# A change to a kernel

A Trainium2 kernel in Tile. Each change is traced through the code before it is run; then its result is given, and at the end why.

## The inputs

From the reference program:

~~~python
kernel_name = 'mk_perceiver_d4_seqx_r4_a4ad10'
~~~

The reference program's inputs, by name, type and shape:

~~~text
x: float32 [2, 256, 256]
ctx_1024: float32 [2, 4096, 256]
L0_xattn_edge_index: int32 [2, 16]
L0_xattn_Wq: float32 [256, 256]
L0_xattn_bq: float32 [256]
L0_xattn_Wk: float32 [256, 256]
L0_xattn_bk: float32 [256]
L0_xattn_Wv: float32 [256, 256]
L0_xattn_bv: float32 [256]
L0_attn_Wq: float32 [256, 256]
L0_attn_bq: float32 [256]
L0_attn_Wk: float32 [256, 256]
L0_attn_bk: float32 [256]
L0_attn_Wv: float32 [256, 256]
L0_attn_bv: float32 [256]
L0_attn_Wo: float32 [256, 256]
L0_attn_bo: float32 [256]
L0_ffn_w_gate: float32 [1024, 256]
L0_ffn_w_up: float32 [1024, 256]
L0_ffn_w_down: float32 [256, 1024]
L1_xattn_Wq: float32 [16, 256, 64]
L1_xattn_bq: float32 [16, 64]
L1_xattn_Wk: float32 [16, 256, 64]
L1_xattn_bk: float32 [16, 64]
L1_xattn_Wv: float32 [16, 256, 64]
L1_xattn_bv: float32 [16, 64]
L1_xattn_Wo: float32 [1024, 256]
L1_xattn_bo: float32 [256]
L1_attn_W_in: float32 [256, 1344]
L1_attn_conv_w: float32 [128, 1, 4]
L1_attn_conv_b: float32 [128]
L1_attn_W_dt: float32 [64, 512]
L1_attn_dt_bias: float32 [512]
L1_attn_A_log: float32 [512, 16]
L1_attn_D: float32 [512]
L1_attn_W_out: float32 [512, 256]
L1_ffn_weight_int8: int8 [256, 256]
L1_ffn_weight_scale: float32 [256, 1]
L1_ffn_bias: float32 [256]
L2_xattn_pe: float32 [512, 64]
L2_xattn_W_in: float32 [256, 256]
L2_xattn_b_in: float32 [256]
L2_xattn_g_ln: float32 [256]
L2_xattn_beta_ln: float32 [256]
L2_xattn_Wp1: float32 [64, 320]
L2_xattn_bp1: float32 [320]
L2_xattn_Wp2: float32 [320, 256]
L2_xattn_bp2: float32 [256]
L2_xattn_a: float32 [1]
L2_xattn_g1: float32 [256]
L2_xattn_be1: float32 [256]
L2_xattn_W1a: float32 [256, 512]
L2_xattn_b1a: float32 [512]
L2_xattn_W1b: float32 [512, 256]
L2_xattn_b1b: float32 [256]
L2_xattn_g2: float32 [256]
L2_xattn_be2: float32 [256]
L2_xattn_W2a: float32 [256, 512]
L2_xattn_b2a: float32 [512]
L2_xattn_W2b: float32 [512, 256]
L2_xattn_b2b: float32 [256]
L2_attn_Wq: float32 [256, 256]
L2_attn_Wk: float32 [256, 256]
L2_attn_Wv: float32 [256, 256]
L2_ffn_norm1_w: float32 [256]
L2_ffn_norm2_w: float32 [256]
L2_ffn_wq: float32 [256, 256]
L2_ffn_wk: float32 [256, 256]
L2_ffn_wv: float32 [256, 256]
L2_ffn_wo: float32 [256, 256]
L2_ffn_router_w: float32 [256, 8]
L2_ffn_sh_gate: float32 [256, 512]
L2_ffn_sh_up: float32 [256, 512]
L2_ffn_sh_down: float32 [512, 256]
L2_ffn_e_gate: float32 [8, 256, 512]
L2_ffn_e_up: float32 [8, 256, 512]
L2_ffn_e_down: float32 [8, 512, 256]
L3_xattn_w_q: float32 [256, 256]
L3_xattn_w_kv: float32 [256, 32]
L3_xattn_w_concat: float32 [256, 256]
L3_attn_gamma: float32 [256]
L3_attn_beta: float32 [256]
L3_attn_Wq: float32 [256, 256]
L3_attn_Wk: float32 [256, 256]
L3_attn_Wv: float32 [256, 256]
L3_attn_Wr: float32 [256, 256]
L3_attn_u_bias: float32 [16, 16]
L3_attn_v_bias: float32 [16, 16]
L3_attn_Wo: float32 [256, 256]
L3_attn_bo: float32 [256]
L3_attn_rel_pos_emb: float32 [2501, 256]
L3_ffn_gate_w: float32 [8, 256]
L3_ffn_gate_b: float32 [8]
L3_ffn_w1: float32 [8, 1024, 256]
L3_ffn_b1: float32 [8, 1024]
L3_ffn_w2: float32 [8, 256, 1024]
L3_ffn_b2: float32 [8, 256]
~~~

## The kernel

This version passes the check below. Parts that the changes do not touch are left out, as marked.

~~~python
from contextlib import ExitStack
from functools import partial
import numpy as np
import concourse.bass as bass
import concourse.tile as tile
from concourse import bass_isa, mybir
from concourse.bass import ds, ts
from concourse.masks import make_identity
F32 = mybir.dt.float32
BF16 = mybir.dt.bfloat16
I8 = mybir.dt.int8
U32 = mybir.dt.uint32
AF = mybir.ActivationFunctionType
ALU = mybir.AluOpType
AX = mybir.AxisListType
PSUM = bass.MemoryType.PSUM
DRAM = bass.MemoryType.DRAM
P = 128
B = 2
L = 256
D = 256
NT = B * L // P
NK = 4096
H = 16
KC = D // P
HK = NK // 2
# ... lines 27 to 46 left out
    both = np.stack([np.cos(ang), np.sin(ang)], 1).astype(np.float32)
# ... lines 48 to 85 left out
def _layout(a):
    f = {}
    ctx = a["ctx_1024"].reshape(B * NK, D)
# ... lines 89 to 144 left out
    cols = {
# ... lines 146 to 172 left out
    rows = {
# ... lines 174 to 182 left out
        at, n = {}, 0
# ... lines 184 to 190 left out
class Perceiver:
    def __init__(self, ctx, tc, dram, col_at, row_at):
        nc = self.nc = tc.nc
        self.tc, self.dram, self.col_at, self.row_at = tc, dram, col_at, row_at
        self.n_evac = 0
        pool = lambda **k: ctx.enter_context(tc.tile_pool(**k))
        self.const = pool(name="const", bufs=1)
        self.xp = pool(name="xp", bufs=2)
        self.wp = pool(name="wp", bufs=4)
        self.sm = pool(name="sm", bufs=4)
        self.ps = pool(name="ps", bufs=3, space=PSUM)
        self.psa = pool(name="psa", bufs=2, space=PSUM)
        self.ident = self.const.tile([P, P], F32, name="ident")
        make_identity(nc, self.ident)
        self.cols = self.const.tile(list(dram["cols"].shape), F32, name="cols")
        nc.sync.dma_start(self.cols, dram["cols"])
    def col(self, name, i=0):
        at, n = self.col_at[name]
        assert i < n
        return self.cols[:, at + i : at + i + 1]
    def colv(self, name):
        at, n = self.col_at[name]
        return self.cols[:, at : at + n]
    def row(self, pool, name):
        at, n = self.row_at[name]
# ... lines 216 to 223 left out
    def bank(self, shape, tag="mm"):
        return self.ps.tile(shape, F32, name=f"ps_{tag}", tag=tag)
    def acc(self, shape):
        return self.psa.tile(shape, F32, name="acc", tag="acc")
    def evac(self, out, in_):
        self.n_evac += 1
        if self.n_evac % 2:
            self.nc.scalar.copy(out, in_)
        else:
            self.nc.vector.tensor_copy(out, in_)
    def mm(self, out, pairs):
        for i, (lhsT, rhs) in enumerate(pairs):
            self.nc.tensor.matmul(out, lhsT, rhs, start=i == 0, stop=i == len(pairs) - 1)
    @staticmethod
    def in_turn(units):
        waiting = None
        for front, back in units:
            got = front()
            if waiting is not None:
                waiting[0](waiting[1])
            waiting = back, got
        waiting[0](waiting[1])
# ... lines 246 to 292 left out
    def linear(self, xT, w, add, out=None):
# ... lines 294 to 299 left out
    def plus_row(self, pool, x, row):
        y = pool.tile([P, NT, D], F32, name="xb", tag="xb")
        for t in range(NT):
            self.nc.gpsimd.tensor_add(y[:, t, :], x[:, t, :], row)
        return y
    def ctx_chunks(self, pool, b):
        out = []
        for c in range(4):
            t = pool.tile([P, KC, 1024], F32, name="ctxT", tag="ctxT")
            self.nc.sync.dma_start(t, self.dram["ctxT"][:, b * 4 + c])
            out.append(t)
        return out
    def ctx_softmax(self, pool, score, scale, shift=None):
        nc = self.nc
        mx = self.sm.tile([P, 8], F32, name="mx", tag="mx")
        halves = []
        for h in range(2):
            s = pool.tile([P, HK], F32, name="S", tag="S")
            for i in range(4):
                j = 4 * h + i
                ps = self.bank([P, 512])
                self.mm(ps, score(j))
                first, op = (scale, ALU.mult) if shift is None else (shift, ALU.add)
                nc.vector.tensor_scalar(
                    s[:, ts(i, 512)], ps, first, None, op, ALU.max, accum_out=mx[:, j : j + 1]
                )
            halves.append(s)
        nm = self.sm.tile([P, 1], F32, name="nm", tag="nm")
        nc.vector.tensor_reduce(nm, mx, AX.X, ALU.max, negate=True)
        k = 1.0
        if shift is not None:
            nc.vector.tensor_scalar_mul(nm, nm, scale)
            k = scale
        sums = self.sm.tile([P, 2], F32, name="sums", tag="sums")
        for h in range(2):
            nc.scalar.activation(halves[h], halves[h], AF.Exp, bias=nm, scale=k, accum_out=sums[:, h : h + 1])
        rec = self.sm.tile([P, 1], F32, name="rec", tag="rec")
        nc.vector.tensor_add(rec, sums[:, 0:1], sums[:, 1:2])
        nc.vector.reciprocal(rec, rec)
        return halves, rec
    def weigh(self, pool, halves, steps):
        nc = self.nc
        prev = None
        for g in range(8):
            ps = self.bank([P, 512], "tr")
            for i in range(4):
                k = 4 * g + i
                nc.tensor.transpose(ps[:, ts(i, P)], halves[k // 16][:, ts(k % 16, P)], self.ident)
            pt = pool.tile([P, 512], F32, name="PT", tag="PT")
            self.evac(pt, ps)
            if prev is not None:
                for i in range(4):
                    steps(4 * (g - 1) + i, prev[:, ts(i, P)])
            prev = pt
        for i in range(4):
            steps(28 + i, prev[:, ts(i, P)])
    def l0_xattn(self, x, cpool):
        nc = self.nc
        with ExitStack() as s:
            pool = s.enter_context(self.tc.tile_pool(name="l0x", bufs=1))
            pt_pool = s.enter_context(self.tc.tile_pool(name="l0x_pt", bufs=4))
            sp = s.enter_context(self.tc.tile_pool(name="l0x_s", bufs=4))
            np_ = s.enter_context(self.tc.tile_pool(name="l0x_c", bufs=4))
            wq, wk = self.weight("l0x_wq"), self.weight("l0x_wk")
            bv = self.row(pool, "l0x_bv")
            xnT = self.to_T(self.layernorm(x))
            qT = pool.tile([P, KC, NT * P], F32, name="qT")
# ... lines 367 to 381 left out
            units = []
            def unit(t, ctx):
                def front():
                    if t % 2 == 0:
                        ctx["T"] = self.ctx_chunks(cpool, t // 2)
                    return self.ctx_softmax(
                        sp,
                        lambda j: [
                            (qkT[:, k, ts(t, P)], ctx["T"][j // 2][:, k, ts(j % 2, 512)]) for k in range(KC)
                        ],
                        1.0 / 16.0,
                        shift=qb[:, t : t + 1],
                    )
                def back(got):
                    halves, rec = got
                    if t % 2 == 0:
                        ctx["rows"] = []
                        for c in range(4):
                            ct = np_.tile([P, 8, D], F32, name="ctx", tag="ctx")
                            nc.sync.dma_start(ct, self.dram["ctx"][:, ds(t // 2 * 32 + c * 8, 8)])
                            ctx["rows"].append(ct)
                    av = self.acc([P, D])
                    self.weigh(
                        pt_pool,
                        halves,
                        lambda k, blk: nc.tensor.matmul(
                            av, blk, ctx["rows"][k // 8][:, k % 8, :], start=k == 0, stop=k == 31
                        ),
                    )
                    nc.vector.tensor_scalar_mul(u[:, t, :], av, rec)
                return front, back
            for b in range(B):
                ctx = {}
                units += [unit(2 * b, ctx), unit(2 * b + 1, ctx)]
            self.in_turn(units)
            wv = self.weight("l0x_wv")
            uT = self.to_T(u, pool, "uT")
            return self.linear(uT, wv, self.plus_row(pool, x, bv))
    def proj_heads(self, pool, name, w, xT, biases=(None,)):
        outs = [pool.tile([P, 4, NT * P], F32, name=f"{name}{i}") for i in range(len(biases))]
        for c in range(4):
            ps = self.bank([P, NT * P])
            self.mm(ps, [(w[:, k, ts(c, P)], xT[:, k, :]) for k in range(KC)])
            for o, bias in zip(outs, biases):
                if bias is None:
                    self.evac(o[:, c, :], ps)
                else:
                    self.nc.vector.tensor_scalar_add(o[:, c, :], ps, self.col(bias, c))
        return outs
    def proj_tokens(self, pool, w, xT, bias=None):
        n = w.shape[2]
        y = pool.tile([P, NT, n], F32, name=f"tok{n}")
        for t in range(NT):
            ps = self.bank([P, n])
            self.mm(ps, [(xT[:, k, ts(t, P)], w[:, k, :]) for k in range(KC)])
            if bias is None:
                self.evac(y[:, t, :], ps)
            else:
                self.nc.vector.tensor_add(y[:, t, :], ps, bias)
        return y
    def rope_heads(self, pool, qk, interleaved):
        nc = self.nc
        tab = pool.tile([P, 2, 2, 8], F32, name="rope")
        nc.sync.dma_start(tab, self.dram["rope"])
        qT = pool.tile([P, 4, NT * P], F32, name="qT")
        kT = pool.tile([P, 4, NT * P], F32, name="kT")
        with self.tc.tile_pool(name="rope", bufs=4) as rp, self.tc.tile_pool(name="rope2", bufs=2) as rp2:
            padded = []
            for t in range(NT):
                v = qk[:, t, :].rearrange("p (h d) -> p h d", d=16)
                pad = rp.tile([P, 2 * H, 32], F32, name="pad")
# ... lines 453 to 460 left out
                shape = [P, 2 * H, 8]
                cos = tab[:, t % 2, 0, :].unsqueeze(1).to_broadcast(shape)
                sin = tab[:, t % 2, 1, :].unsqueeze(1).to_broadcast(shape)
                tmp = [rp2.tile(shape, F32, name=f"rt{i}", tag=f"rt{i}") for i in range(4)]
# ... lines 465 to 470 left out
                padded.append(pad.rearrange("p (s h) d -> p s (h d)", s=2))
            for s, dst in enumerate((qT, kT)):
                for c in range(4):
                    ps = self.bank([P, NT * P], "tr")
                    for t in range(NT):
                        nc.tensor.transpose(ps[:, ts(t, P)], padded[t][:, s, ts(c, P)], self.ident)
                    self.evac(dst[:, c, :], ps)
        return qT, kT
    def self_attention(self, pool, qT, kT, v, scale, extra=None):
        nc = self.nc
        z = pool.tile([P, NT, D], F32, name="z")
        with self.tc.tile_pool(name="sa_p", bufs=4) as sp, self.tc.tile_pool(name="sa_pt", bufs=4) as pp:
            def front(t):
                b = t // 2
                more = extra(t) if extra is not None else None
                nm = self.sm.tile([P, H], F32, name="nmh", tag="nmh")
                sums = self.sm.tile([P, H], F32, name="sumh", tag="sumh")
                halves = []
                for j in range(2):
                    pr = sp.tile([P, HK], F32, name="Pr", tag="Pr")
                    prh = pr.rearrange("p (h k) -> p h k", k=L)
                    for r in range(4):
                        ps = self.bank([P, 2, L])
                        rows = slice(32 * r, 32 * r + 16)
                        for i in range(2):
                            c = 2 * j + i
                            nc.tensor.matmul(
                                ps[:, i, :],
                                qT[rows, c, ts(t, P)],
                                kT[rows, c, ts(b, L)],
                                start=True,
                                stop=True,
                            )
                        src = ps
                        if more is not None:
                            src = prh[:, ds(r, 2, step=4), :]
                            nc.vector.tensor_add(src, ps, more[:, ds(8 * j + r, 2, step=4), :])
                        neg = nm[:, ds(8 * j + r, 2, step=4)]
                        nc.vector.tensor_reduce(neg, src, AX.X, ALU.max, negate=True)
                        nc.vector.tensor_scalar_mul(neg, neg, scale)
                        for i in range(2):
                            h = 8 * j + 4 * i + r
                            nc.scalar.activation(
                                prh[:, 4 * i + r, :],
                                src[:, i, :],
                                AF.Exp,
                                bias=nm[:, h : h + 1],
                                scale=scale,
                                accum_out=sums[:, h : h + 1],
                            )
                    halves.append(pr)
                rec = self.sm.tile([P, H], F32, name="rech", tag="rech")
                nc.vector.reciprocal(rec, sums)
                return halves, rec
            def back(t, got):
                halves, rec = got
                av = self.acc([P, D])
                def step(k, blk):
                    h, kt = divmod(k, 2)
                    nc.tensor.matmul(
                        av[:, ts(h, 16)], blk, v[:, t // 2 * 2 + kt, ts(h, 16)], start=kt == 0, stop=kt == 1
                    )
                self.weigh(pp, halves, step)
                nc.vector.tensor_mul(
                    z[:, t, :].rearrange("p (h d) -> p h d", d=16),
                    av.rearrange("p (h d) -> p h d", d=16),
                    rec.unsqueeze(2).to_broadcast([P, H, 16]),
                )
            self.in_turn([(partial(front, t), partial(back, t)) for t in range(NT)])
        return z
    def l0_attn(self, x):
        with self.tc.tile_pool(name="l0a", bufs=1) as pool:
            wqk, wv, wo = self.weight("l0a_wqk"), self.weight("l0a_wv"), self.weight("l0a_wo")
            bias = self.row(pool, "l0a_b")
            xnT = self.to_T(self.layernorm(x))
            qk = self.proj_tokens(pool, wqk, xnT, bias[:, 0:512])
            v = self.proj_tokens(pool, wv, xnT, bias[:, 512:768])
            qT, kT = self.rope_heads(pool, qk, interleaved=False)
            z = self.self_attention(pool, qT, kT, v, 0.25)
            zT = self.to_T(z, pool, "zT")
            return self.linear(zT, wo, self.plus_row(pool, x, bias[:, 768:1024]))
    def ternary(self, pool, name):
        nc = self.nc
        w = self.weight(name)
        n = w.shape[1] * w.shape[2]
        flat = w.rearrange("p k n -> p (k n)")
        part = self.sm.tile([P, 1], F32, name="part", tag="part")
        nc.vector.tensor_reduce(part, flat, AX.X, ALU.add, apply_absolute_value=True)
        total = self.sm.tile([P, 1], F32, name="total", tag="total")
        nc.gpsimd.partition_all_reduce(total, part, P, bass_isa.ReduceOp.add)
        mean = pool.tile([P, 1], F32, name=f"mean_{name}")
        nc.vector.tensor_scalar(mean, total, 1.0 / (P * n), 1e-5, ALU.mult, ALU.max)
        inv = self.sm.tile([P, 1], F32, name="winv", tag="winv")
        nc.vector.reciprocal(inv, mean)
        nc.vector.tensor_scalar(flat, flat, inv, ROUND, ALU.mult, ALU.add)
        nc.vector.tensor_scalar(flat, flat, ROUND, -1.0, ALU.subtract, ALU.max)
        q = pool.tile(list(w.shape), BF16, name=f"q_{name}")
        nc.vector.tensor_scalar_min(q.rearrange("p k n -> p (k n)"), flat, 1.0)
        return q, mean
    def act_quant(self, x):
        nc = self.nc
        step = self.sm.tile([P, NT], F32, name="step", tag="step")
        nc.vector.tensor_reduce(step, x, AX.X, ALU.max, apply_absolute_value=True)
        nc.vector.tensor_scalar_max(step, step, 1e-5)
        inv = self.sm.tile([P, NT], F32, name="sinv", tag="sinv")
        nc.vector.reciprocal(inv, step)
        nc.vector.tensor_scalar_mul(inv, inv, 127.0)
        nc.vector.tensor_scalar_mul(step, step, 1.0 / 127.0)
        for t in range(NT):
            nc.vector.tensor_scalar(x[:, t, :], x[:, t, :], inv[:, t : t + 1], ROUND, ALU.mult, ALU.add)
            nc.vector.tensor_scalar(x[:, t, :], x[:, t, :], ROUND, -128.0, ALU.subtract, ALU.max)
            nc.vector.tensor_scalar_min(x[:, t, :], x[:, t, :], 127.0)
        return step
    def l0_ffn(self, x):
        nc = self.nc
        with self.tc.tile_pool(name="l0f", bufs=1) as pool, self.tc.tile_pool(name="l0f2", bufs=3) as p2:
            wg, mg = self.ternary(pool, "l0f_wg")
            wu, mu = self.ternary(pool, "l0f_wu")
            wd, md = self.ternary(pool, "l0f_wd")
            xn = self.layernorm(x)
            sx = self.act_quant(xn)
            xT = self.to_T(xn, pool, "xqT", dtype=BF16)
            sg = self.sm.tile([P, NT], F32, name="sg", tag="sg")
            nc.vector.tensor_scalar_mul(sg, sx, mg)
            su = self.sm.tile([P, NT], F32, name="su", tag="su")
            nc.vector.tensor_scalar_mul(su, sx, mu)
            h = pool.tile([P, NT, 1024], F32, name="h")
            for t in range(NT):
                for j in range(2):
                    pg, pu = self.bank([P, 512]), self.bank([P, 512])
                    self.mm(pg, [(xT[:, k, ts(t, P)], wg[:, k, ts(j, 512)]) for k in range(KC)])
                    self.mm(pu, [(xT[:, k, ts(t, P)], wu[:, k, ts(j, 512)]) for k in range(KC)])
                    g = p2.tile([P, 512], F32, name="gate")
                    nc.scalar.activation(g, pg, AF.Silu, scale=sg[:, t : t + 1])
                    nc.vector.scalar_tensor_tensor(
                        h[:, t, ts(j, 512)], pu, su[:, t : t + 1], g, ALU.mult, ALU.mult
                    )
            sh = self.act_quant(h)
            hT = self.to_T(h, pool, "hqT", dtype=BF16)
            sd = self.sm.tile([P, NT], F32, name="sd", tag="sd")
            nc.vector.tensor_scalar_mul(sd, sh, md)
            y = self.xp.tile([P, NT, D], F32, name="xres", tag="xres")
            for t in range(NT):
                ps = self.bank([P, D])
                self.mm(ps, [(hT[:, k, ts(t, P)], wd[:, k, :]) for k in range(8)])
                nc.vector.scalar_tensor_tensor(y[:, t, :], ps, sd[:, t : t + 1], x[:, t, :], ALU.mult, ALU.add)
            return y
    def l1_xattn(self, x, cpool):
        nc = self.nc
# ... lines 620 to 717 stand in the diff
        nc.vector.scalar_tensor_tensor(e, v, -1.0, v, ALU.mult, ALU.max)
        nc.scalar.activation(e, e, AF.Exp, scale=-1.0)
        nc.vector.tensor_scalar_add(q, e, 2.0)
        nc.vector.reciprocal(q, q)
        nc.vector.tensor_mul(e, e, q)
        nc.vector.tensor_mul(q, e, e)
        nc.vector.tensor_scalar_mul(p, q, 1.0 / 15.0)
        for k in range(6, 0, -1):
            nc.vector.scalar_tensor_tensor(p, p, 1.0 / (2 * k + 1), q, ALU.add, ALU.mult)
        nc.vector.scalar_tensor_tensor(p, p, 1.0, e, ALU.add, ALU.mult)
        nc.vector.tensor_scalar_max(v, v, 0.0)
        nc.vector.scalar_tensor_tensor(out, p, 2.0, v, ALU.mult, ALU.add)
    def l1_attn(self, x):
        nc = self.nc
        T = NT * P
        with ExitStack() as s:
            pool = s.enter_context(self.tc.tile_pool(name="l1a", bufs=1))
            p3 = s.enter_context(self.tc.tile_pool(name="l1a3", bufs=3))
            win = pool.tile([P, KC, 1344], F32, name="win")
            nc.sync.dma_start(win, self.dram["l1a_win"])
            wdt = self.weight("l1a_wdt")
            wout = self.weight("l1a_wout")
            mats = {}
            for n in "egfx":
                src = self.dram[f"spread_{n}"]
                mats[n] = pool.tile(list(src.shape), F32, name=f"mat_{n}")
                nc.sync.dma_start(mats[n], src)
            xnT = self.to_T(self.layernorm(x))
            def project(at, n):
                ps = self.bank([n, T])
                self.mm(ps, [(win[:, k, at : at + n], xnT[:, k, :]) for k in range(KC)])
                return ps
            zs = pool.tile([P, 4, T], F32, name="zs")
            for j in range(4):
                nc.scalar.activation(zs[:, j, :], project(j * P, P), AF.Silu)
            xpad = pool.tile([P, B, L + 3], F32, name="xpad")
            nc.gpsimd.memset(xpad[:, :, 0:3], 0.0)
            nc.vector.tensor_copy(xpad[:, :, 3:], project(512, P).rearrange("p (b l) -> p b l", b=B))
            xc = pool.tile([P, B, L], F32, name="xc")
            nc.vector.tensor_scalar_mul(xc, xpad[:, :, 0:L], self.col("conv_w", 0))
            for k in range(1, 4):
                nc.vector.scalar_tensor_tensor(
                    xc, xpad[:, :, k : k + L], self.col("conv_w", k), xc, ALU.mult, ALU.add
                )
            nc.scalar.activation(xc, xc, AF.Silu, bias=self.col("conv_b"))
            bT = pool.tile([P, T], F32, name="bT")
            self.evac(bT, project(640, P))
            cT = pool.tile([P, 4, T], F32, name="cT")
            for j in range(4):
                self.evac(cT[:, j, :], project(768 + j * P, P))
            dtT = pool.tile([64, T], F32, name="dtT")
            self.evac(dtT, project(1280, 64))
            dt2 = self.sm.tile([P, 4], F32, name="dt2", tag="dt2")
            nc.vector.tensor_scalar_mul(dt2, self.colv("dt_bias"), 2.0)
            neg_a = pool.tile([P, 64], F32, name="neg_a")
            nc.scalar.activation(neg_a, self.colv("a_log"), AF.Exp)
# ... lines 774 to 776 left out
            for j in range(4):
# ... lines 778 to 782 left out
                self.evac(xr[:, j, :], ps)
# ... lines 784 to 787 left out
            for g in range(8):
                ps = self.bank([P, T])
                self.mm(ps, [(mats["f"][:, ts(g, P)], bT)])
                self.evac(bg[:, g, :], ps)
            yz = pool.tile([P, 4, T], F32, name="yz")
            for j in range(4):
                ys = self.acc([P, T])
                for i in range(16):
                    pd, px = self.bank([P, T]), self.bank([P, T], "tr")
# ... lines 797 to 800 left out
                    nc.scalar.activation(a, pd, AF.Exp, scale=neg_a[:, n : n + 1])
# ... lines 802 to 804 left out
                    for b in range(B):
                        nc.vector.tensor_tensor_scan(
                            h[:, ts(b, L)], a[:, ts(b, L)], bb[:, ts(b, L)], 0.0, ALU.mult, ALU.add
# ... lines 808 to 812 left out
                nc.vector.scalar_tensor_tensor(
                    yz[:, j, :], xr[:, j, :], self.col("ssm_d", j), ys, ALU.mult, ALU.add
# ... lines 815 to 817 left out
    def l1_ffn(self, x):
        nc = self.nc
        with self.tc.tile_pool(name="l1f", bufs=1) as pool:
            w8 = pool.tile([P, KC, D], I8, name="w8")
            nc.sync.dma_start(w8, self.dram["l1f_w"].bitcast(I8))
            w = pool.tile([P, KC, D], BF16, name="w")
            nc.vector.tensor_copy(w, w8)
            rows = self.row(pool, "l1f")
            xn = self.layernorm(x)
            part = self.sm.tile([P, 1], F32, name="part", tag="part")
            nc.vector.tensor_reduce(part, xn, AX.XY, ALU.max, apply_absolute_value=True)
            step = self.sm.tile([P, 1], F32, name="total", tag="total")
            nc.gpsimd.partition_all_reduce(step, part, P, bass_isa.ReduceOp.max)
            nc.vector.tensor_scalar(step, step, 1.0 / 127.0, 1e-5, ALU.mult, ALU.max)
            inv = self.sm.tile([P, 1], F32, name="winv", tag="winv")
            nc.vector.reciprocal(inv, step)
            nc.vector.tensor_scalar(xn, xn, inv, ROUND, ALU.mult, ALU.add)
# ... lines 835 to 837 left out
            xb = self.plus_row(pool, x, rows[:, D : 2 * D])
            y = self.xp.tile([P, NT, D], F32, name="xres", tag="xres")
            for t in range(NT):
                ps = self.bank([P, D])
                self.mm(ps, [(xT[:, k, ts(t, P)], w[:, k, :]) for k in range(KC)])
                nc.vector.scalar_tensor_tensor(y[:, t, :], ps, step, rows[:, 0:D], ALU.mult, ALU.mult)
                nc.vector.tensor_add(y[:, t, :], y[:, t, :], xb[:, t, :])
            return y
    def ffn2(self, pool, x, gain, shift, wa, ba, wb, row):
# ... lines 847 to 850 left out
        for c in range(4):
            ps = self.bank([P, NT * P])
            self.mm(ps, [(wa[:, k, ts(c, P)], yT[:, k, :]) for k in range(KC)])
            nc.scalar.activation(hT[:, c, :], ps, AF.Silu, bias=self.col(ba, c))
        out = pool.tile([P, NT, D], F32, name="ffn_out", tag="ffn_out")
        return self.linear(hT, wb, self.plus_row(pool, x, row), out=out)
    def l2_xattn(self, x):
        nc = self.nc
        with ExitStack() as s:
            pool = s.enter_context(self.tc.tile_pool(name="l2x", bufs=1))
            p2 = s.enter_context(self.tc.tile_pool(name="l2x2", bufs=2))
            cc = []
            for b in range(B):
                t = pool.tile([P, KC, 1024], F32, name=f"c{b}")
                nc.sync.dma_start(t, self.dram["ctxT"][:, 4 * b])
                cc.append(t)
            win = self.weight("l2x_win")
            rows = self.row(pool, "l2x")
            row = lambda i: rows[:, ts(i, D)]
            def const(name, src):
                t = pool.tile(list(src.shape), F32, name=name)
                nc.sync.dma_start(t, src)
                return t
            peT = const("peT", self.dram["l2x_pe"])
            wp1 = const("wp1", self.dram["l2x_wp1"])
            wp2 = const("wp2", self.dram["l2x_wp2"])
            fh = const("fh", self.dram["fh"])
            fz = const("fz", self.dram["fz"])
            finv = const("finv", self.dram["finv"])
            h1 = pool.tile([P, 3, 512], F32, name="h1")
            for c, n in enumerate((P, P, 64)):
                ps = self.bank([n, 512])
                self.mm(ps, [(wp1[:, c * P : c * P + n], peT)])
                nc.scalar.activation(h1[:n, c, :], ps, AF.Silu, bias=self.col("bp1", c)[:n])
            rate = self.sm.tile([P, 1], F32, name="rate", tag="rate")
            nc.scalar.activation(rate, self.col("decay"), AF.Exp)
            nc.vector.tensor_scalar_mul(rate, rate, -1.0)
            win_t = self.sm.tile([P, 4], F32, name="win_t", tag="win_t")
            nc.scalar.activation(win_t, self.colv("taps"), AF.Exp, scale=rate)
            filt = pool.tile([P, 2, 2, D], F32, name="filt")
            for u in range(2):
                for ph in range(2):
                    ps = self.bank([P, D])
                    cols = ds(2 * P * u + ph, P, step=2)
                    self.mm(ps, [(h1[:n, c, cols], wp2[:n, c, :]) for c, n in enumerate((P, P, 64))])
# ... lines 896 to 899 left out
            for c in range(5):
# ... lines 901 to 903 left out
                self.evac(fs[:, c], ps)
            zn = pool.tile([P, 16, D], F32, name="zn")
            for u in range(4):
                for b in range(B):
                    ps = self.bank([P, 2, D])
                    for ph in range(2):
                        cols = ds(2 * P * u + ph, P, step=2)
                        self.mm(ps[:, ph, :], [(cc[b][:, k, cols], win[:, k, :]) for k in range(KC)])
                    nc.vector.tensor_add(
                        zn[:, ts(2 * u + b, 2), :], ps, row(0).unsqueeze(1).to_broadcast([P, 2, D])
                    )
            self.layernorm(zn)
            for i in range(16):
                nc.gpsimd.tensor_mul(zn[:, i, :], zn[:, i, :], row(1))
                nc.gpsimd.tensor_add(zn[:, i, :], zn[:, i, :], row(2))
            conv = pool.tile([P, NT, D], F32, name="conv")
            for b in range(B):
                prods = []
                for c in range(2):
                    sp = []
                    for part in range(2):
                        ps = self.bank([P, 2, D])
                        self.mm(
                            ps,
                            [
                                (fz[:, u, ts(2 * part + c, P)], zn[:, ts(2 * u + b, 2), :])
# ... lines 930 to 932 left out
                        sp.append(ps)
                    re, im = sp
# ... lines 935 to 962 left out
    def l2_attn(self, x):
        with self.tc.tile_pool(name="l2a", bufs=1) as pool:
            wqk, wv = self.weight("l2a_wqk"), self.weight("l2a_wv")
            xnT = self.to_T(self.layernorm(x))
            qk = self.proj_tokens(pool, wqk, xnT)
            v = self.proj_tokens(pool, wv, xnT)
            qT, kT = self.rope_heads(pool, qk, interleaved=True)
# ... lines 970 to 973 left out
    def l2_ffn(self, x):
        nc = self.nc
        T = NT * P
        with ExitStack() as s:
            pool = s.enter_context(self.tc.tile_pool(name="l2f", bufs=1))
            p2 = s.enter_context(self.tc.tile_pool(name="l2f2", bufs=2))
            p3 = s.enter_context(self.tc.tile_pool(name="l2f3", bufs=3))
            wq, wk, wv = self.weight("l2f_wq"), self.weight("l2f_wk"), self.weight("l2f_wv")
# ... lines 982 to 988 left out
            zT = self.to_T(z, pool, "zT")
# ... lines 990 to 995 left out
            for t in range(NT):
                ps = self.bank([P, 8])
                self.mm(ps, [(h2T[:, k, ts(t, P)], router[:, k, :]) for k in range(KC)])
                nm = self.sm.tile([P, 1], F32, name="nm", tag="nm")
                nc.vector.tensor_reduce(nm, ps, AX.X, ALU.max, negate=True)
                pr = self.sm.tile([P, 8], F32, name="probs", tag="probs")
                tot = self.sm.tile([P, 1], F32, name="tot", tag="tot")
# ... lines 1003 to 1042 left out
        at = self.sm.tile([P, 8], U32, name="at", tag="at")
# ... lines 1044 to 1048 left out
    def l3_xattn(self, x, cpool):
        nc = self.nc
        with ExitStack() as s:
            pool = s.enter_context(self.tc.tile_pool(name="l3x", bufs=1))
            kp = s.enter_context(self.tc.tile_pool(name="l3x_k", bufs=2))
            pt_pool = s.enter_context(self.tc.tile_pool(name="l3x_pt", bufs=16))
            wq, wk, wv = self.weight("l3x_wq"), self.weight("l3x_wk"), self.weight("l3x_wv")
            xnT = self.to_T(self.layernorm(x))
            (qT,) = self.proj_heads(pool, "qT", wq, xnT)
            z = pool.tile([P, NT, D], F32, name="z")
            def keys(b):
                cT = self.ctx_chunks(cpool, b)
                kT = kp.tile([P, NK], F32, name="kT", tag="kT")
                for j in range(8):
                    ps = self.bank([P, 512])
                    self.mm(ps, [(wk[:, k, :], cT[j // 2][:, k, ts(j % 2, 512)]) for k in range(KC)])
                    nc.scalar.activation(kT[:, ts(j, 512)], ps, AF.Identity, bias=self.col("lead"))
                v = kp.tile([P, 32, 32], F32, name="v", tag="v")
                nc.gpsimd.memset(v[:, :, 16:17], 1.0)
                nc.gpsimd.memset(v[:, :, 17:32], 0.0)
                ps = self.bank([P, 32, 16])
                for kt in range(32):
                    self.mm(ps[:, kt, :], [(cT[kt // 8][:, k, ts(kt % 8, P)], wv[:, k, :]) for k in range(KC)])
                nc.vector.tensor_copy(v[:, :, 0:16], ps)
                return kT, v
            kv = {}
            def maxima(t):
                if t % 2 == 0:
                    kv[t // 2] = keys(t // 2)
                kT, _ = kv[t // 2]
                mx = self.sm.tile([P, 4, 4, 8], F32, name="mx4", tag="mx4", bufs=2)
                for c in range(4):
                    for j in range(8):
                        for r in (2, 3, 0, 1):
                            rows = slice(32 * r, 32 * r + 17)
# ... lines 1084 to 1103 left out
            def weighing(t):
                kT, v = kv[t // 2]
                q = ready.pop(t)
                av = self.acc([P, 512])
                for u in range(16):
                    pts = []
                    for kt in (2 * u, 2 * u + 1):
                        for r in range(4):
                            def one(kt=kt, r=r, pts=pts):
                                rows = slice(32 * r, 32 * r + 17)
# ... lines 1114 to 1117 left out
                                pt = pt_pool.tile([P, 512], F32, name="PT", tag="PT")
# ... lines 1119 to 1122 left out
                def last():
                    flush()
                    zT = pt_pool.tile([P, 512], F32, name="zT", tag="zT", bufs=1)
# ... lines 1126 to 1129 left out
                    heads = ps.rearrange("p c (r w) -> p (c r) w", w=32)
                    rec = self.sm.tile([P, H], F32, name="rech", tag="rech")
# ... lines 1132 to 1139 left out
            def flush(keep=0):
                while len(todo) > keep:
                    av, v, pts = todo.pop(0)
# ... lines 1143 to 1162 left out
            zT = self.to_T(z, pool, "zTT")
            return self.linear(zT, self.weight("l3x_wo"), x)
    def l3_attn(self, x):
        nc = self.nc
        with ExitStack() as s:
            pool = s.enter_context(self.tc.tile_pool(name="l3a", bufs=1))
            p2 = s.enter_context(self.tc.tile_pool(name="l3a2", bufs=2))
# ... lines 1170 to 1172 left out
            wq, wk = self.weight("l3a_wq"), self.weight("l3a_wk")
            xn = self.layernorm(self.layernorm(x), eps=1e-6)
            xnT = self.to_T(xn, gain="gamma", shift="beta")
# ... lines 1176 to 1180 left out
            def shifted(t):
                first = P if t % 2 == 0 else 0
                bd = p2.tile([P, H, W], F32, name="bd", tag="bd", bufs=1)
                for h in range(H):
                    rows = slice(32 * (h % 4), 32 * (h % 4) + 16)
# ... lines 1186 to 1193 left out
                back = p2.tile([P, H, L], F32, name="bd_shift", tag="bd_shift")
# ... lines 1195 to 1202 left out
        with self.tc.tile_pool(name="l3f", bufs=1) as pool, self.tc.tile_pool(name="l3f2", bufs=2) as p2:
# ... lines 1204 to 1245 left out
def perceiver(tc, dram, out, col_at, row_at, layers=LAYERS):
# ... lines 1247 to 1262 left out
    dram = {
        k[3:]: nc.dram_tensor(k, v.shape, mybir.dt.from_np(v.dtype), kind="ExternalInput").ap()
        for k, v in arrays.items()
    }
# ... lines 1267 to 1275 left out
~~~

## The check

Each version is built for the chip and then run in the instruction-level simulator with its race detector on. The run must end, and the outputs must be finite and agree with the reference within bounds. A version can fail by a data race, a semaphore race, a deadlock, NaN or inf, wrong values, a read of memory that it has not written, or a refusal by the build. The simulator fills memory that was never written with NaN and refuses most reads of bytes that still belong to an earlier tile. Tile gives a tile its slot at its first write; tiles of one tag take their slots in the order in which the code first writes them, while other ready work may be reordered; a deadlock over slots is found when the kernel is built. The race detector takes semaphore waits and drains, with what follows from them, as order. Queue order serves between TensorE's matmuls and transposes, except in the row-tile case below; on another engine it does not order a compute instruction's write after an earlier compute instruction's read, whatever the distance. It also counts as data races, when nothing orders them, two engines on one PSUM bank and 32-partition quadrant, reads included; two matmuls from different row tiles of one tiling mode into one bank and quadrant; and two Pool instructions in which different Q7 cores both read or both write the same 16 partitions, the cores being counted from each operand's start partition. A wait on an engine's compute instruction covers its earlier compute instructions. Most reads of SBUF or PSUM bytes last written under another tensor's name are refused, padding included.

## Change 1, to the kernel above

~~~diff
--- before.py
+++ after.py
@@ -620,98 +620,174 @@
         with ExitStack() as s:
             pool = s.enter_context(self.tc.tile_pool(name="l1x", bufs=1))
             p2 = s.enter_context(self.tc.tile_pool(name="l1x2", bufs=2))
-            pt_pool = s.enter_context(self.tc.tile_pool(name="l1x_pt", bufs=4))
-            sp = s.enter_context(self.tc.tile_pool(name="l1x_s", bufs=4))
+            pt_pool = s.enter_context(self.tc.tile_pool(name="l1x_pt", bufs=5))
+            sp = s.enter_context(self.tc.tile_pool(name="l1x_s", bufs=20))
             xnT = self.to_T(self.layernorm(x))
             wq, wk, wv, wo = (self.weight(f"l1x_w{n}") for n in "qkvo")
             rows = self.row(pool, "l1x_b")
-            xb = self.plus_row(pool, x, rows[:, 1024:1280])
             y = self.xp.tile([P, NT, D], F32, name="xres", tag="xres")
-            def keys(b, pr, got):
-                qT = p2.tile([P, L], F32, name="qT", tag="qT")
-                ps = self.bank([P, L])
-                self.mm(ps, [(wq[:, k, ts(pr, P)], xnT[:, k, ts(b, L)]) for k in range(KC)])
-                nc.vector.tensor_scalar_add(qT, ps, self.col("l1x_bq", pr))
-                got["q"], got["k"] = qT, []
-                for h in range(2):
-                    kh = p2.tile([P, HK], F32, name="kT", tag="kT")
-                    for i in range(4):
-                        j = 4 * h + i
-                        ps = self.bank([P, 512])
-                        self.mm(
-                            ps,
-                            [(wk[:, k, ts(pr, P)], got["ctx"][j // 2][:, k, ts(j % 2, 512)]) for k in range(KC)],
-                        )
-                        nc.scalar.activation(kh[:, ts(i, 512)], ps, AF.Identity, bias=self.col("l1x_bk", pr))
-                    got["k"].append(kh)
-            def values(pr, got):
-                got["v"] = []
-                for h in range(2):
-                    vh = p2.tile([P, 16, P], F32, name="v", tag="v")
-                    for g in range(4):
-                        ps = self.bank([P, 4, P])
-                        for i in range(4):
-                            kt = 16 * h + 4 * g + i
-                            self.mm(
-                                ps[:, i, :],
-                                [
-                                    (got["ctx"][kt // 8][:, k, ts(kt % 8, P)], wv[:, k, ts(pr, P)])
-                                    for k in range(KC)
-                                ],
+            for t in range(NT):
+                nc.gpsimd.tensor_add(y[:, t, :], x[:, t, :], rows[:, 1024:1280])
+            class Unit:
+                def __init__(self, b, c, pr, batch, half):
+                    self.b, self.c, self.pr, self.batch, self.half = b, c, pr, batch, half
+            def begin(u):
+                if u.c == 0 and u.pr == 0:
+                    B_ = u.batch
+                    B_["q"] = pool.tile([P, 8, L], F32, name="qT", tag="qT")
+                    for pr in range(8):
+                        ps = self.bank([P, L], "tr")
+                        self.mm(ps, [(wq[:, k, ts(pr, P)], xnT[:, k, ts(u.b, L)]) for k in range(KC)])
+                        nc.vector.tensor_scalar_add(B_["q"][:, pr, :], ps, self.col("l1x_bq", pr))
+                    B_["z"] = pool.tile([P, 2, 1024], F32, name="z", tag="z")
+                    B_["nm"] = p2.tile([P, 2, 2, H], F32, name="nm2", tag="nm2")
+                    B_["sum"] = p2.tile([P, 2, 2, H], F32, name="sum2", tag="sum2")
+                    B_["zT"] = pool.tile([P, 8, L], F32, name="zT", tag="zT")
+                if u.pr == 0:
+                    u.half["ctx"] = []
+                    for i in range(2):
+                        t = cpool.tile([P, KC, 1024], F32, name="ctxT", tag="ctxT", bufs=3)
+                        nc.sync.dma_start(t, self.dram["ctxT"][:, u.b * 4 + u.c * 2 + i])
+                        u.half["ctx"].append(t)
+                u.k = p2.tile([P, HK], F32, name="kT", tag="kT")
+            def keys(u, i):
+                ps = self.bank([P, 512], "tr")
+                self.mm(
+                    ps, [(wk[:, k, ts(u.pr, P)], u.half["ctx"][i // 2][:, k, ts(i % 2, 512)]) for k in range(KC)]
+                )
+                nc.scalar.activation(u.k[:, ts(i, 512)], ps, AF.Identity, bias=self.col("l1x_bk", u.pr))
+            def values(u, g):
+                if g == 0:
+                    u.v = p2.tile([P, 16, P], F32, name="v", tag="v")
+                ps = self.bank([P, 4, P], "tr")
+                for i in range(4):
+                    kt = 4 * g + i
+                    self.mm(
+                        ps[:, i, :],
+                        [(u.half["ctx"][kt // 8][:, k, ts(kt % 8, P)], wv[:, k, ts(u.pr, P)]) for k in range(KC)],
+                    )
+                self.evac(u.v[:, ts(g, 4), :], ps)
+            def scores(u, d):
+                qt, j = divmod(d, 4)
+                if d == 0:
+                    u.s = {}
+                if j == 0:
+                    u.mx = p2.tile([P, 2, 4], F32, name="mx2", tag="mx2")
+                    u.parts = p2.tile([P, 2, 4], F32, name="parts", tag="parts")
+                got = []
+                for hh in range(2):
+                    part = slice(64 * hh, 64 * hh + 64)
+                    ps = self.bank([P, 512])
+                    nc.tensor.matmul(
+                        ps, u.batch["q"][part, u.pr, ts(qt, P)], u.k[part, ts(j, 512)], start=True, stop=True
+                    )
+                    got.append(ps)
+                for hh in range(2):
+                    u.s[qt, hh, j] = sp.tile([P, 512], F32, name="S", tag="S")
+                    nc.vector.tensor_scalar(
+                        u.s[qt, hh, j], got[hh], 1.0, None, ALU.mult, ALU.max,
+                        accum_out=u.mx[:, hh, j : j + 1],
+                    )
+                if j == 3:
+                    heads = ts(u.pr, 2)
+                    nm, sums = u.batch["nm"][:, u.c, qt, heads], u.batch["sum"][:, u.c, qt, heads]
+                    nc.vector.tensor_reduce(nm, u.mx, AX.X, ALU.max, negate=True)
+                    for k in range(4):
+                        for hh in range(2):
+                            nc.scalar.activation(
+                                u.s[qt, hh, k], u.s[qt, hh, k], AF.Exp, bias=nm[:, hh : hh + 1],
+                                accum_out=u.parts[:, hh, k : k + 1],
                             )
-                        self.evac(vh[:, ts(g, 4), :], ps)
-                    got["v"].append(vh)
-            def unit(b, pr, hh, qt, batch, pair):
-                part = slice(64 * hh, 64 * hh + 64)
-                def front():
-                    if (hh, qt) == (0, 0):
-                        if pr == 0:
-                            batch["ctx"] = self.ctx_chunks(cpool, b)
-                            batch["z"] = p2.tile([P, 2, 1024], F32, name="z", tag="z", bufs=1)
-                        pair["ctx"] = batch["ctx"]
-                        keys(b, pr, pair)
-                    return self.ctx_softmax(
-                        sp, lambda j: [(pair["q"][part, ts(qt, P)], pair["k"][j // 4][part, ts(j % 4, 512)])], 1.0
-                    )
-                def back(got):
-                    halves, rec = got
-                    if (hh, qt) == (0, 0):
-                        values(pr, pair)
-                    av = self.acc([P, 64])
-                    self.weigh(
-                        pt_pool,
-                        halves,
-                        lambda k, blk: nc.tensor.matmul(
-                            av, blk, pair["v"][k // 16][:, k % 16, part], start=k == 0, stop=k == 31
-                        ),
-                    )
-                    cols = slice(pr * P + 64 * hh, pr * P + 64 * hh + 64)
-                    nc.vector.scalar_tensor_tensor(
-                        batch["z"][:, qt, cols], av, rec, rows[:, cols], ALU.mult, ALU.add
-                    )
-                    if (pr, hh, qt) == (7, 1, 1):
-                        finish(b, batch["z"])
-                return front, back
-            def finish(b, z):
-                zT = pool.tile([P, 8, L], F32, name="zT", tag="zT")
-                for g in range(4):
-                    ps = self.bank([P, 2, L], "tr")
+                    nc.vector.tensor_reduce(sums, u.parts, AX.X, ALU.add)
+            def turn(u, d):
+                u.pt = []
+                for hh in range(2):
+                    ps = self.bank([P, 2, 2, P], "tr")
                     for i in range(2):
                         for qt in range(2):
-                            nc.tensor.transpose(ps[:, i, ts(qt, P)], z[:, qt, ts(2 * g + i, P)], self.ident)
-                    self.evac(zT[:, ts(g, 2), :], ps)
+                            nc.tensor.transpose(ps[:, i, qt, :], u.s[qt, hh, d // 2][:, ts(2 * d % 4 + i, P)], self.ident)
+                    pt = pt_pool.tile([P, 2, L], F32, name="PT", tag="PT")
+                    self.evac(pt, ps.rearrange("p i t q -> p i (t q)"))
+                    u.pt.append(pt)
+                return d, u.pt
+            def weigh(u, d, pts):
+                if d == 0:
+                    u.av = self.acc([P, L])
+                for i in range(2):
+                    for hh in range(2):
+                        part = slice(64 * hh, 64 * hh + 64)
+                        kt = 2 * d + i
+                        nc.tensor.matmul(u.av[part], u.v[:, kt, part], pts[hh][:, i, :], start=kt == 0, stop=kt == 15)
+            def end(u):
+                zc = p2.tile([P, L], F32, name="zc", tag="zc")
+                self.evac(zc, u.av)
+                ps = self.bank([P, 2, P], "tr")
                 for qt in range(2):
-                    t = 2 * b + qt
-                    ps = self.bank([P, D])
-                    self.mm(ps, [(zT[:, c, ts(qt, P)], wo[:, c, :]) for c in range(8)])
-                    nc.vector.tensor_add(y[:, t, :], ps, xb[:, t, :])
+                    nc.tensor.transpose(ps[:, qt, :], zc[:, ts(qt, P)], self.ident)
+                z = u.batch["z"][:, :, ts(u.pr, P)]
+                if u.c == 0:
+                    self.evac(z, ps)
+                    return
+                heads = ts(u.pr, 2)
+                nm, sums = u.batch["nm"][:, :, :, heads], u.batch["sum"][:, :, :, heads]
+                both = [P, 2, 2, 2]
+                low = self.sm.tile([P, 2, 2], F32, name="low", tag="low")
+                nc.vector.tensor_tensor(low, nm[:, 0], nm[:, 1], ALU.min)
+                w = self.sm.tile(both, F32, name="wh", tag="wh")
+                for c in range(2):
+                    nc.vector.tensor_sub(w[:, c], low, nm[:, c])
+                nc.scalar.activation(w, w, AF.Exp)
+                tot = self.sm.tile(both, F32, name="tot2", tag="tot2")
+                nc.vector.tensor_mul(tot, w, sums)
+                nc.vector.tensor_add(low, tot[:, 0], tot[:, 1])
+                nc.vector.reciprocal(low, low)
+                for c in range(2):
+                    nc.vector.tensor_mul(w[:, c], w[:, c], low)
+                shape = [P, 2, 2, 64]
+                split = lambda v: v.rearrange("p t (h d) -> p t h d", d=64)
+                zn = p2.tile([P, 2, P], F32, name="zn2", tag="zn2")
+                nc.vector.tensor_mul(split(zn), split(ps), w[:, 1].unsqueeze(3).to_broadcast(shape))
+                nc.vector.tensor_mul(split(z), split(z), w[:, 0].unsqueeze(3).to_broadcast(shape))
+                nc.vector.tensor_add(zn, zn, z)
+                nc.gpsimd.tensor_add(zn, zn, rows[:, ts(u.pr, P)].unsqueeze(1).to_broadcast([P, 2, P]))
+                ps = self.bank([P, 2, P], "tr")
+                for qt in range(2):
+                    nc.tensor.transpose(ps[:, qt, :], zn[:, qt, :], self.ident)
+                self.evac(u.batch["zT"][:, u.pr, :], ps.rearrange("p t q -> p (t q)"))
+                if u.pr == 7:
+                    for qt in range(2):
+                        t = 2 * u.b + qt
+                        ps = self.bank([P, D], "tr")
+                        self.mm(ps, [(u.batch["zT"][:, c, ts(qt, P)], wo[:, c, :]) for c in range(8)])
+                        nc.vector.tensor_add(y[:, t, :], ps, y[:, t, :])
             units = []
             for b in range(B):
                 batch = {}
-                for pr in range(8):
-                    pair = {}
-                    units += [unit(b, pr, hh, qt, batch, pair) for hh in range(2) for qt in range(2)]
-            self.in_turn(units)
+                for c in range(2):
+                    half = {}
+                    units += [Unit(b, c, pr, batch, half) for pr in range(8)]
+            n = len(units)
+            for i in range(-2, n):
+                now, soon, later = (units[k] if 0 <= k < n else None for k in (i, i + 1, i + 2))
+                if later is not None:
+                    begin(later)
+                waiting = None
+                for d in range(8):
+                    if soon is not None:
+                        scores(soon, d)
+                    if later is not None and d % 2 == 0:
+                        keys(later, d // 2)
+                    if now is not None:
+                        got = turn(now, d)
+                    if soon is not None and d % 2 == 1:
+                        values(soon, d // 2)
+                    if now is not None:
+                        if waiting is not None:
+                            weigh(now, *waiting)
+                        waiting = got
+                if now is not None:
+                    weigh(now, *waiting)
+                    end(now)
             return y
     def softplus(self, out, v, e, q, p):
         nc = self.nc
~~~

### Trace

1. The diff in order.
   - Pools: `pt_pool` goes from 4 to 5 buffers. `sp` goes from 4 to 20, now holding 512-column tiles.
   - `xb` goes away; Pool writes `x` plus the bias row into `y`.
   - `begin`: makes `qT`, `z`, `zT` (in `pool`, `bufs=1`), `nm2`, `sum2`, `kT` (in `p2`, 2) and `ctxT` with `bufs=3`. Eight projections go into "tr" banks.
   - `keys` and `values`: "tr" banks into `kT` and `v`.
   - `scores`: two "mm" banks per call, two `S` tiles, `mx2`, `parts`, then `Exp`.
   - `turn`: transposes into "tr" banks, evacuated to `PT`.
   - `weigh`: accumulates into `av` of tag "acc".
   - `end`: merges the context halves, transposes, and makes the output projection.
   - Driver: a three-deep pipeline, `now`, `soon`, `later`, for i from -2 to 31 over 32 units.

2. PSUM count. `ps` has 3 buffers for each of the tags "mm" and "tr", so 6 banks; `psa` adds 2, giving 8. The largest shape, `[P, 2, 2, P]`, is 512 fp32, one bank. The count fits.

3. Accumulation in `weigh`. Do two open groups in one bank clear each other's bits? The output is `u.av[part]`, partitions 0-63 for hh=0 and 64-127 for hh=1. The Trainium skill's PSUM page gives the zero region as the bank times the written quadrants, here quadrants 0-1 and 2-3. Both matmuls contract over all 128 rows, so no different row tiles are involved. kt runs 0, 1 at d=0, 6, 7 at d=3 and 14, 15 at d=7, matching `start=kt == 0` and `stop=kt == 15`. The groups stay apart.

4. `scores` uses row tiles at partitions 0 and 64. Each writes its own `self.bank([P, 512])`, and a bank is reused only after VectorE has read it, which waited on TensorE. `mx2` has all four columns written for both hh before `tensor_reduce` at j=3. `parts` has its eight columns written by eight `Exp` calls before the sum. No unwritten read appears.

5. `ctxT` with 3 buffers. At i=6, `later` is unit 8 (c=1, pr=0) and needs two new chunks, while `values(unit 7, g)` still needs two old ones: four against three. New chunk 0 takes the free slot. Old chunk 0 is last read by g=1, at d=3 (`kt // 8` is 0 for kt 0..7). New chunk 1 is first read by `keys(later, 2)`, at d=4. The slot is free by then, so this closes. How `cpool` itself is made, and whether the tag is used there with another count, is in left-out lines.

6. `S` with 20 buffers. At the start of a steady trip, `now` holds 16, leaving 4. `scores(soon, 0)` and `scores(soon, 1)` take 2 each, making 20. `turn(now, 1)` is the last reader of the four j=0 tiles (`d // 2` is 0), which feeds d=2 and d=3. At d=4 the four j=1 tiles are back. It closes, but only while `turn(now, d)` makes progress along with `scores(soon, d)`.

7. `kT` and `v`. `later` writes `kT` while `soon` reads the other; `soon` writes `v` while `now` reads the other. Two slots suffice for each.

8. `qT` has one slot. Who still reads the old one when the next batch writes it? The condition is `u.c == 0 and u.pr == 0`. Units 0..15 are batch 0 and unit 16 opens batch 1, so the second `begin` of this kind falls at i=14, with `now` = unit 14, `soon` = unit 15 and `later` = unit 16. The driver runs `begin(later)` before the d loop. After it come the eight calls `scores(unit 15, d)`, which read `u.batch["q"]` of batch 0. The old `qT` can be released only after the matmuls of `scores(15, 7)`.

9. Does reordering save this? The new tile's first write is `nc.vector.tensor_scalar_add(B_["q"][:, pr, :], ps, ...)`. It must be held until step 8's release. Its source is `ps = self.bank([P, L], "tr")`. The projections pr=0, 1, 2 fill the three "tr" banks. None is released, since its only reader is the held addition; pr=3 waits for a bank.

10. What can go on at i=14 without a "tr" bank? Each transpose of `turn(14, d)` needs `self.bank([P, 2, 2, P], "tr")`, and all three slots are taken. `keys(16, 0)` and `values(15, 0)` use the same tag. `scores(15, 0)` and `scores(15, 1)` use "mm" banks and take the last four `S` slots. `scores(15, 2)` then needs `S` slots that only `turn(14, 1)` frees. Its matmuls may fill "mm" banks, but the `tensor_scalar` that empties them has no output slot. With three "mm" banks and two tiles per call, the matmuls of d=7 cannot be reached.

11. The cycle: new `qT` write → release of old `qT` → `scores(15, 7)` → `S` slots → `turn(14, 1)` → "tr" banks → new `qT` write. Could `turn(14, ...)` have run before unit 16's projections? Tiles of tag "tr" are first written in code order, and the eight projection banks precede those of `turn(14, 0)`. Could 4 free `S` slots be an undercount? Unit 13's tiles are all released by then, unit 14 holds 16, and 20 - 16 = 4, against 16 that unit 15 needs. The cycle stands on every schedule.

12. Other single-slot tiles. `z` of batch 1 is first written in `end(unit 16)`, after `end(unit 15)` has read the old one. `zT` is first written in a c=1 `end`, well after batch 0's output projection. Neither adds a cycle. `nm2` and `sum2` have two slots.

13. `end` arithmetic. `nm` is the negated maximum, so `min` picks the larger maximum, and `low - nm[c]` equals m_c - M, which is at most 0. The weights exp(m_c - M)/total match the merge. One VectorE product reads one PSUM operand with an SBUF one, which is legal. Pool's `zn` and `y` operands are in SBUF.

14. Space. The local pools grow by about 9 KiB if `cpool` held four chunks before. The total cannot be formed from the printed lines, so nothing is concluded from it.

15. Weighing. Arithmetic, accumulation groups and the chunk rotation hold. The single `qT` slot, written one unit before its last reader through banks that reader's progress needs, forms a closed wait that is found when the kernel is built. The forecast is a deadlock over slots.

Verdict before the run: it deadlocks (chance of passing: 7 in 100).

### Result

The version deadlocked.

~~~text
DeadlockException: Deadlock detected!
Tile w_l1a_wdt_11941 (needed by I-11942, InstDMACopy from kernel.py::222) is waiting for a slot of tag 'w' of pool 'wp' (bufs=4); all of that tag's slots are held by w_l1x_wk_1961, w_l1x_wo_1965, w_l1x_wq_1959, w_l1x_wv_1963.
Tile ctxT_6499 (needed by I-6500, InstDMACopy from kernel.py::650) is waiting for a slot of tag 'ctxT' (without tag= or offset=, a tile's tag is its name) of pool 'l1_xattn_ctx' (bufs=3); all of that tag's slots are held by ctxT_3960, ctxT_3962, ctxT_6497.
Tile S_6572 (needed by I-6573, InstTensorScalarPtr from kernel.py::687) is waiting for a slot of tag 'S' (without tag= or offset=, a tile's tag is its name) of pool 'l1x_s' (bufs=20); all of that tag's slots are held by S_6150, S_6152, S_6176, S_6178, S_6214, S_6216, S_6244, S_6246, S_6292, S_6294, S_6322, S_6324, S_6358, S_6360, S_6388, S_6390, S_6508, S_6510, S_6534, S_6536.
Tile qT_6460 (needed by I-6464, InstTensorScalarPtr from kernel.py::641) is waiting for a slot of tag 'qT' (without tag= or offset=, a tile's tag is its name) of pool 'l1x' (bufs=1); all of that tag's slots are held by qT_1974.
Tile ps_tr_6473 (needed by I-6474, InstMatmult from kernel.py::236) is waiting for a slot of tag 'tr' of pool 'ps' (bufs=3); all of that tag's slots are held by ps_tr_6461, ps_tr_6465, ps_tr_6469.
Tile ps_mm_6600 (needed by I-6601, InstMatmult from kernel.py::681) is waiting for a slot of tag 'mm' of pool 'ps' (bufs=3); all of that tag's slots are held by ps_mm_6568, ps_mm_6570, ps_mm_6598.
If the tiles on a line above must be live at the same time, raise bufs= for their tag or give some of them another tag.
  line 1349, in kernel: nc, arrays = build(inputs)
  line 1344, in build: with tile.TileContext(nc) as tc:
~~~

## Trying a fix

Steps 8 to 11 found this cycle: `qT_6460` waits on `qT_1974`, `ps_tr_6473` on three undrained projection banks, and `S_6572` on twenty held tiles. One persistent `qT`, refilled one `pr` slice per c=0 unit, needs no second slot; each old slice was last read seven trips earlier.

~~~diff
--- before.py
+++ after.py
@@ -629,15 +629,15 @@
             for t in range(NT):
                 nc.gpsimd.tensor_add(y[:, t, :], x[:, t, :], rows[:, 1024:1280])
+            q = pool.tile([P, 8, L], F32, name="qT", tag="qT")
             class Unit:
                 def __init__(self, b, c, pr, batch, half):
                     self.b, self.c, self.pr, self.batch, self.half = b, c, pr, batch, half
             def begin(u):
+                if u.c == 0:
+                    ps = self.bank([P, L], "tr")
+                    self.mm(ps, [(wq[:, k, ts(u.pr, P)], xnT[:, k, ts(u.b, L)]) for k in range(KC)])
+                    nc.vector.tensor_scalar_add(q[:, u.pr, :], ps, self.col("l1x_bq", u.pr))
                 if u.c == 0 and u.pr == 0:
                     B_ = u.batch
-                    B_["q"] = pool.tile([P, 8, L], F32, name="qT", tag="qT")
-                    for pr in range(8):
-                        ps = self.bank([P, L], "tr")
-                        self.mm(ps, [(wq[:, k, ts(pr, P)], xnT[:, k, ts(u.b, L)]) for k in range(KC)])
-                        nc.vector.tensor_scalar_add(B_["q"][:, pr, :], ps, self.col("l1x_bq", pr))
                     B_["z"] = pool.tile([P, 2, 1024], F32, name="z", tag="z")
                     B_["nm"] = p2.tile([P, 2, 2, H], F32, name="nm2", tag="nm2")
@@ -680,5 +680,5 @@
                     ps = self.bank([P, 512])
                     nc.tensor.matmul(
-                        ps, u.batch["q"][part, u.pr, ts(qt, P)], u.k[part, ts(j, 512)], start=True, stop=True
+                        ps, q[part, u.pr, ts(qt, P)], u.k[part, ts(j, 512)], start=True, stop=True
                     )
                     got.append(ps)
~~~

Unit 16 now overwrites only slice 0, last read by `scores` of unit 8 at i=7, and every later overwrite likewise follows its reader in code order. Batch 0 still finds slice 7 intact in unit 15. The printed tile sizes do not grow. The `S` and `ctxT` rotations close by the counts in steps 5 and 6. What remains is the unprinted space total, or a race or value fault that the build failure hid. Chance of passing: 82 in 100.

The patched version passed the check.

The pass confirms that refilling `qT` by slices breaks the slot cycle and that the hidden rest builds and runs. It cures the fault with the same bytes; the patched version was not run on a chip. The eight projections are no longer issued together, and the pipeline stays. Untested: issuing the eight projections after the d loop.

## Why change 1 failed

The deciding rule comes from the check's statement: Tile gives a slot at a tile's first write, and tiles of one tag are first written in code order, so the transposes cannot pass the held projections. Before the change, `qT` was one `[P, L]` tile per pair with two slots. Its single projection followed the fronts that read the previous pair's tile, so no reader of an old tile stood behind a held write.

On a chip. The build stops while the instructions are being ordered, so no program exists and nothing reaches a chip.

The trace in hindsight. Steps 8 to 11 decided it, and their counts hold: one `qT` slot, three "tr" banks, and 20 `S` slots as 16 plus 4. Step 10 also foresaw the "mm" banks filling.

Step 5 left open how `cpool` is made; the message settles that its `ctxT` tag has 3 slots there. Its rotation closes in the patched version; in the failing one it stalled only because the `values` calls of unit 15 need "tr" banks. Step 14 left the space total open. The patched version, with equal `qT` bytes, fits.

To carry over. When a software pipeline prepares a later batch ahead of the current one, find for each tag whose slots are all taken, `bufs=1` being the plainest case, the first write of the new tile and the last reader of the old tile whose slot it needs. If the write comes first in code order, check whether that reader's progress needs banks or slots that the held write keeps occupied, directly or through tiles of one tag that are first written in code order.
